# Hand-synchronised five-engine macaron block: latent attention between two half-weight quantised FFNs, software-pipelined over 16 batches

A Trainium2 kernel in raw Bass, reviewed for correctness before it was run.

## The reference

~~~python
import numpy as np
import jax
import jax.numpy as jnp
def _softmax(x, axis=-1):
    return jax.nn.softmax(x, axis=axis)
def _gelu(x):
    return jax.nn.gelu(x, approximate=True)
def _silu(x):
    return jax.nn.silu(x)
def _sigmoid(x):
    return jax.nn.sigmoid(x)
def _layernorm(x, axis=-1, eps=1e-05):
    m = jnp.mean(x, axis=axis, keepdims=True)
    v = jnp.var(x, axis=axis, keepdims=True)
    return (x - m) / jnp.sqrt(v + eps)
def _scatter_add(tgt, idx, src, axis=0):
    return tgt.at[idx].add(src)
def _segment_sum(src, seg, n):
    return jax.ops.segment_sum(src, seg, n)
kernel_name = 'mk_macaron_d1_jaxref_r8_867f2d'
def setup_inputs(seed: int=0):
    np.random.seed(seed)
    _w = jnp.asarray
    def _L0_attn_setup():
        import jax, jax.numpy as jnp
        import numpy as np
        B, L, D = (2, 256, 128)
        H, HD = (16, 64)
        LD = 32
        key = jax.random.key(seed)
        ks = jax.random.split(key, 6)
        s = lambda fan_in: 1.0 / np.sqrt(fan_in)
        x_bld = jax.random.normal(ks[0], (B, L, D), dtype=jnp.float32)
        Wq = jax.random.normal(ks[1], (D, H, HD), dtype=jnp.float32) * s(D)
        Wkv_down = jax.random.normal(ks[2], (D, LD), dtype=jnp.float32) * s(D)
        Wk_up = jax.random.normal(ks[3], (LD, H, HD), dtype=jnp.float32) * s(LD)
        Wv_up = jax.random.normal(ks[4], (LD, H, HD), dtype=jnp.float32) * s(LD)
        Wout = jax.random.normal(ks[5], (H, HD, D), dtype=jnp.float32) * s(H * HD)
        return {'x_bld': x_bld, 'Wq': Wq, 'Wkv_down': Wkv_down, 'Wk_up': Wk_up, 'Wv_up': Wv_up, 'Wout': Wout}
    _L0_attn_in = _L0_attn_setup()
    def _L0_ffn_setup():
        import jax, jax.numpy as jnp
        import numpy as np
        INT4_QMAX = 7.0
        def simulate_quantize_int4(w):
            scale = jnp.max(jnp.abs(w)) / INT4_QMAX
            q = jnp.clip(jnp.round(w / scale), -8.0, 7.0)
            return q * scale
        key = jax.random.key(seed)
        k_x, k_w, k_bias, k_a, k_b = jax.random.split(key, 5)
        d_in, features, rank = (128, 128, 16)
        x = jax.random.normal(k_x, (4, 1024, d_in), dtype=jnp.float32)
        kernel = jax.random.normal(k_w, (d_in, features), dtype=jnp.float32)
        bias = jax.random.normal(k_bias, (features,), dtype=jnp.float32)
        a = jax.random.normal(k_a, (d_in, rank), dtype=jnp.float32) * (1.0 / np.sqrt(d_in))
        b = jax.random.normal(k_b, (rank, features), dtype=jnp.float32) * 0.01
        return {'x': x, 'kernel': kernel, 'bias': bias, 'a': a, 'b': b}
    _L0_ffn_in = _L0_ffn_setup()
    _d = {'L0_attn_x_bld': _L0_attn_in['x_bld'], 'L0_attn_Wq': _L0_attn_in['Wq'], 'L0_attn_Wkv_down': _L0_attn_in['Wkv_down'], 'L0_attn_Wk_up': _L0_attn_in['Wk_up'], 'L0_attn_Wv_up': _L0_attn_in['Wv_up'], 'L0_attn_Wout': _L0_attn_in['Wout'], 'L0_ffn_kernel': _L0_ffn_in['kernel'], 'L0_ffn_bias': _L0_ffn_in['bias'], 'L0_ffn_a': _L0_ffn_in['a'], 'L0_ffn_b': _L0_ffn_in['b']}
    _x0 = _d['L0_attn_x_bld']
    _d['L0_attn_x_bld'] = jax.random.normal(jax.random.fold_in(jax.random.key(seed), 1), (16, 512, 128), dtype=_x0.dtype)
    del _x0
    return _d
def reference(L0_attn_x_bld, L0_attn_Wq, L0_attn_Wkv_down, L0_attn_Wk_up, L0_attn_Wv_up, L0_attn_Wout, L0_ffn_kernel, L0_ffn_bias, L0_ffn_a, L0_ffn_b):
    def _L0_attn_ref(x_bld, Wq, Wkv_down, Wk_up, Wv_up, Wout):
        import jax, jax.numpy as jnp
        import numpy as np
        B, L, D = (2, 256, 128)
        H, HD = (16, 64)
        LD = 32
        q_blhd = jnp.einsum('bld,dhk->blhk', x_bld, Wq)
        latent_bll = jnp.einsum('bld,dc->blc', x_bld, Wkv_down)
        k_blhd = jnp.einsum('blc,chk->blhk', latent_bll, Wk_up)
        v_blhd = jnp.einsum('blc,chk->blhk', latent_bll, Wv_up)
        attn = jnp.einsum('bqhd,bkhd->bhqk', q_blhd, k_blhd) / jnp.sqrt(jnp.asarray(HD, dtype=x_bld.dtype))
        l = x_bld.shape[1]
        mask = (jnp.arange(l)[None, :] <= jnp.arange(l)[:, None])[None, None]
        neg_inf = jnp.finfo(attn.dtype).min
        attn = jax.nn.softmax(jnp.where(mask, attn, neg_inf), axis=-1)
        y_blhd = jnp.einsum('bhqk,bkhd->bqhd', attn, v_blhd)
        return jnp.einsum('bqhd,hdo->bqo', y_blhd, Wout)
    def _L0_ffn_ref(x, kernel, bias, a, b):
        import jax, jax.numpy as jnp
        import numpy as np
        INT4_QMAX = 7.0
        def simulate_quantize_int4(w):
            scale = jnp.max(jnp.abs(w)) / INT4_QMAX
            q = jnp.clip(jnp.round(w / scale), -8.0, 7.0)
            return q * scale
        w = simulate_quantize_int4(kernel)
        y = jnp.einsum('bsd,df->bsf', x, w) + bias
        lora = jnp.einsum('bsr,rf->bsf', jnp.einsum('bsd,dr->bsr', x, a), b)
        return y + lora
    x = L0_attn_x_bld
    x = x + 0.5 * _L0_ffn_ref(_layernorm(x, axis=-1), L0_ffn_kernel, L0_ffn_bias, L0_ffn_a, L0_ffn_b)
    x = x + _L0_attn_ref(_layernorm(x, axis=-1), L0_attn_Wq, L0_attn_Wkv_down, L0_attn_Wk_up, L0_attn_Wv_up, L0_attn_Wout)
    x = x + 0.5 * _L0_ffn_ref(_layernorm(x, axis=-1), L0_ffn_kernel, L0_ffn_bias, L0_ffn_a, L0_ffn_b)
    return x
_drawn_inputs = setup_inputs
def setup_inputs(seed=0):
    import zlib
    import numpy as np
    out = dict(_drawn_inputs(seed))
    spreads = {}
    factors = {'L0_ffn_a': 8.0, 'L0_ffn_b': 8.0}
    for name, (base, spread) in spreads.items():
        noise = np.random.default_rng([zlib.crc32(name.encode()), seed]).standard_normal(out[name].shape)
        drawn = base * np.exp(spread * noise) if base else spread * noise
        out[name] = jnp.asarray(drawn.astype(out[name].dtype))
    for name, factor in factors.items():
        out[name] = (out[name] * factor).astype(out[name].dtype)
    return out
~~~

## The kernel

A first version; none has passed the check yet.

The kernel computes FFN, causal latent attention and FFN again for 16 batches of 512 tokens. It folds Wq·Wk and Wv·Wout into latent-space weights and the LoRA product into the int4-quantised FFN weight. Each round attends to batch t while it finds row maxima for t+1, prepares t+2 and finishes t-1, with parity buffers and semaphores as the only ordering. Scores use float32r matmuls on a high/low split of queries and keys, with the negated row maximum carried as a 97th contraction row.

~~~python
from contextlib import ExitStack
import concourse.bass as bass
from concourse import mybir
F32 = mybir.dt.float32
F32R = mybir.dt.float32r
ALU = mybir.AluOpType
ACT = mybir.ActivationFunctionType
AX = mybir.AxisListType
P = 128
B, L, D = 16, 512, 128
H, HD, LD = 16, 64, 32
RANK = 16
TT = L // P
HG = P // LD
G = H // HG
EPS = 1e-5
QMAX = 7.0
MASKED = -3.0e38
ROUND = 1.5 * 2.0 ** 23
KS = 3 * LD
KM = KS + 1
F_UNITS = 9
HALF = H // 2
PAIRS = HALF // 2 * TT
A_UNITS = 2 * (PAIRS + 1)
T_UNITS = 3
STEPS = G * TT
SCORES = STEPS * HG
DMA = 16
Q_DMAS = 3 * HG
def wait_batch(eng, sem, t, off, per, k):
    if isinstance(t, int):
        if t * per + off * per + k > 0:
            eng.wait_ge(sem, t * per + off * per + k)
    else:
        eng.wait_ge(sem, t * per + (off * per + k))
def nth(par):
    return DMA // 2, DMA - DMA // 2 * par
def units_of(s):
    first, n = 2, STEPS - 2
    return [] if s < first else list(range((s - first) * A_UNITS // n, (s - first + 1) * A_UNITS // n))
def macaron_block(nc, x, wq, wkv_down, wk_up, wv_up, wout, ffn_w, ffn_bias, ffn_a, ffn_b, out):
    ctx = ExitStack()
    with ctx:
        def sb(name, shape, dt=F32):
            return ctx.enter_context(nc.sbuf_tensor(name, shape, dt))
        def sem(name):
            return ctx.enter_context(nc.semaphore(name))
        x_tiles = x.rearrange("b (i p) d -> b p i d", p=P)
        out_tiles = out.rearrange("b (i p) d -> b p i d", p=P)
        wq_in = sb("wq_in", [P, H * HD])
        wk_in = sb("wk_in", [LD, H * HD])
        wv_in = sb("wv_in", [LD, H * HD])
        wout_in = sb("wout_in", [P, H // 2, D])
        wkv3 = sb("wkv3", [P, 3, LD])
        ffn_in = sb("ffn_in", [P, D])
        a_in = sb("a_in", [P, RANK])
        b_in = sb("b_in", [RANK, D])
        half_bias = sb("half_bias", [P, D])
        identity = sb("identity", [P, P])
        ones = sb("ones", [P, P])
        neg_half = sb("neg_half", [P, TT])
        corner = sb("corner", [P, 2, P])
        wq_t = sb("wq_t", [P, H // 2, D])
        wk_t = sb("wk_t", [P, H // 2, LD])
        wv_t = sb("wv_t", [P, H // 2, LD])
        a_t = sb("a_t", [RANK, P])
        w_query = sb("w_query", [P, H // 2, 2, LD])
        w_out = sb("w_out", [P, G, D])
        w_ffn = sb("w_ffn", [P, D])
        absmax = sb("absmax", [P, 4])
        quant = sb("quant", [P, 2, D])
        x_in = sb("x_in", [P, 2, TT, D])
        xb = sb("xb", [P, TT, D])
        x1 = sb("x1", [P, 2, TT, D])
        x1_back = sb("x1_back", [P, TT, D])
        x2 = sb("x2", [P, TT, D])
        x2b = sb("x2b", [P, TT, D])
        x3 = sb("x3", [P, TT, D])
        f_stats = sb("f_stats", [P, 2, TT, 6])
        f_mv = sb("f_mv", [P, 2, TT, 2])
        f_var = sb("f_var", [P, 2, TT])
        f_rstd = sb("f_rstd", [P, 2, TT])
        t_stats = sb("t_stats", [P, TT, 6])
        t_mv = sb("t_mv", [P, TT, 2])
        t_var = sb("t_var", [P, TT])
        t_rstd = sb("t_rstd", [P, TT])
        xn = sb("xn", [P, TT, D])
        xn_t = sb("xn_t", [P, L])
        xn3 = sb("xn3", [P, TT, D])
        xn3_t = sb("xn3_t", [P, L])
        q_high = sb("q_high", [P, G, L], F32R)
        q_low = sb("q_low", [P, G, L], F32R)
        lat_staged = sb("lat_staged", [P, TT, LD])
        keys_staged = sb("keys_staged", [KS, L], F32R)
        q_stack = [sb(f"q_stack{i}", [KM, H, L], F32R) for i in range(2)]
        keys = [sb(f"keys{i}", [KM, L], F32R) for i in range(2)]
        lat = [sb(f"lat{i}", [P, TT, LD]) for i in range(2)]
        neg_max = sb("neg_max", [P, H * TT])
        neg_max_t = [sb(f"neg_max_t{i}", [HALF * TT, P], F32R) for i in range(2)]
        probs = [sb(f"probs{i}", [P, HG, L]) for i in range(2)]
        den_inv = sb("den_inv", [P, L])
        y_norm = sb("y_norm", [P, G, L])
        banks = [ctx.enter_context(nc.psum_tensor(f"bank{i}", [P, L], F32)) for i in range(2, 8)]
        pair = ctx.enter_context(nc.psum_tensor("pair", [P, 2, L], F32))
        front, tail, score0, score1, y_bank, den_bank = banks
        scores = [score0, score1]
        w_loaded = sem("w_loaded")
        const_made = sem("const_made")
        w_pe = sem("w_pe")
        w_dve = sem("w_dve")
        w_chain = sem("w_chain")
        x_loaded = [sem("x_loaded0"), sem("x_loaded1")]
        xb_made = sem("xb_made")
        f_dve = sem("f_dve")
        f_moments = sem("f_moments")
        f_pool = sem("f_pool")
        f_rstd_made = sem("f_rstd_made")
        f_normed = sem("f_normed")
        f_full = sem("f_full")
        f_free = sem("f_free")
        qh_made = sem("qh_made")
        kh_made = sem("kh_made")
        x1_saved = [sem("x1_saved0"), sem("x1_saved1")]
        x1_loaded = sem("x1_loaded")
        q_stacked = [sem("q_stacked0"), sem("q_stacked1")]
        keys_landed = sem("keys_landed")
        lat_landed = sem("lat_landed")
        a_full = sem("a_full")
        a_masked = sem("a_masked")
        a_free = sem("a_free")
        max_landed = [sem("max_landed0"), sem("max_landed1")]
        s_full = sem("s_full")
        exp_done = sem("exp_done")
        p_ready = sem("p_ready")
        pv_done = sem("pv_done")
        y_inv = sem("y_inv")
        y_free = sem("y_free")
        t_dve = sem("t_dve")
        t_moments = sem("t_moments")
        t_pool = sem("t_pool")
        t_rstd_made = sem("t_rstd_made")
        x2b_made = sem("x2b_made")
        t_normed = sem("t_normed")
        t_full = sem("t_full")
        t_free = sem("t_free")
        out_stored = sem("out_stored")
        waits_passed = sem("waits_passed")
        def wait_batch_alone(eng, sem, t, off, per, k):
            wait_batch(eng, sem, t, off, per, k)
            eng.sem_inc(waits_passed, 1)
        def stages(t):
            known = isinstance(t, int)
            return [not known or 0 <= t + off < B for off in (0, 1, 2, -1)]
        LOOP_FROM, LOOP_TO = 2, B - 4
        def rounds(eng, one_round):
            for t in range(-2, LOOP_FROM):
                one_round(t, t % 2)
            with eng.Fori(LOOP_FROM, LOOP_TO, 2) as t:
                one_round(t, 0)
                one_round(t + 1, 1)
            for t in range(LOOP_TO, B + 1):
                one_round(t, t % 2)
        block = ctx.enter_context(nc.Block())
        @block.sync
        def _(sp):
            for dst, src in (
                (wq_in[:], wq.rearrange("d h k -> d (h k)")),
                (wk_in[:], wk_up.rearrange("c h k -> c (h k)")),
                (wv_in[:], wv_up.rearrange("c h k -> c (h k)")),
                (wout_in[:], wout.rearrange("(g e) k o -> (e k) g o", e=2)),
                (ffn_in[:], ffn_w), (a_in[:], ffn_a), (b_in[:], ffn_b),
                (wkv3[:, 0, :], wkv_down), (wkv3[:, 1, :], wkv_down), (wkv3[:, 2, :], wkv_down),
                (half_bias[:], ffn_bias.rearrange("(o f) -> o f", o=1).broadcast_to([P, D])),
            ):
                sp.dma_start(dst, src).then_inc(w_loaded, DMA)
            sp.dma_start(x_in[:, 0], x_tiles[0]).then_inc(x_loaded[0], DMA)
            def one_round(t, par):
                attend, top, prep, end = stages(t)
                if end:
                    wait_batch_alone(sp, x1_saved[1 - par], t, -1, *nth(1 - par))
                    wait_batch_alone(sp, t_free, t, -2, T_UNITS, 1)
                    sp.dma_start(x1_back[:], out_tiles[t - 1]).then_inc(x1_loaded, DMA)
                if not isinstance(t, int) or t + 3 < B:
                    wait_batch_alone(sp, f_normed, t, 1, 2, 1)
                    wait_batch_alone(sp, xb_made, t, 1, 1, 1)
                    sp.dma_start(x_in[:, 1 - par], x_tiles[t + 3]).then_inc(x_loaded[1 - par], DMA)
                if prep:
                    wait_batch_alone(sp, f_free, t, 2, F_UNITS, 2)
                    sp.dma_start(out_tiles[t + 2], x1[:, par]).then_inc(x1_saved[par], DMA)
                if end:
                    wait_batch_alone(sp, t_free, t, -1, T_UNITS, 3)
                    sp.dma_start(out_tiles[t - 1], x3[:]).then_inc(out_stored, DMA)
                def stack_queries(half):
                    wait_batch_alone(sp, f_free, t, 2, F_UNITS, 3 + 2 * (half + 1))
                    wait_batch_alone(sp, s_full, t, 0, SCORES, SCORES // 2 * (half + 1))
                    g0 = 2 * half
                    for e in range(HG):
                        for part, src in enumerate((q_high, q_high, q_low)):
                            dst = q_stack[par][part * LD:(part + 1) * LD, g0 * HG:(g0 + 2) * HG, :]
                            dst = dst.rearrange("c (g e) l -> c g e l", e=HG)[:, :, e, :]
                            sp.dma_start(dst.bitcast(F32), src[e * LD:(e + 1) * LD, g0:g0 + 2, :].bitcast(F32)).then_inc(q_stacked[half], DMA)
                def place_max(half):
                    wait_batch_alone(sp, a_free, t, 1, A_UNITS, (half + 1) * (PAIRS + 1))
                    dst = q_stack[1 - par][KS:KM, half * HALF:(half + 1) * HALF, :].rearrange("o h (i q) -> o (h i) q", q=P)
                    sp.dma_start(dst.bitcast(F32), neg_max_t[half][:].bitcast(F32)).then_inc(max_landed[half], DMA)
                if prep:
                    stack_queries(0)
                if top:
                    place_max(0)
                if prep:
                    wait_batch_alone(sp, f_free, t, 2, F_UNITS, 8)
                    wait_batch_alone(sp, s_full, t, 0, SCORES, SCORES)
                    sp.dma_start(keys[par][0:KS, :].bitcast(F32), keys_staged[:].bitcast(F32)).then_inc(keys_landed, DMA)
                    stack_queries(1)
                    wait_batch_alone(sp, f_free, t, 2, F_UNITS, 9)
                    wait_batch_alone(sp, pv_done, t, 0, STEPS, STEPS)
                    sp.dma_start(lat[par][:], lat_staged[:]).then_inc(lat_landed, DMA)
                if top:
                    place_max(1)
            rounds(sp, one_round)
            sp.wait_ge(out_stored, DMA * B)
            for saved in x1_saved:
                sp.wait_ge(saved, DMA * B // 2)
        @block.gpsimd
        def _(pool):
            nc.gpsimd.memset(identity[:], 0.0).then_inc(const_made, 1)
            nc.gpsimd.memset(ones[:], 1.0).then_inc(const_made, 1)
            nc.gpsimd.memset(neg_half[:], -0.5).then_inc(const_made, 1)
            nc.gpsimd.memset(corner[:], 0.0).then_inc(const_made, 1)
            pool.wait_ge(const_made, 6)
            nc.gpsimd.affine_select(out=identity[:], in_=identity[:], compare_op=ALU.not_equal, fill=1.0, base=0,
                                    pattern=[[-1, P]], channel_multiplier=1).then_inc(const_made, 1)
            nc.gpsimd.affine_select(out=corner[:], in_=corner[:], compare_op=ALU.is_ge, fill=MASKED, base=0,
                                    pattern=[[0, 2], [-1, P]], channel_multiplier=1).then_inc(const_made, 1)
            pool.wait_ge(w_dve, 1)
            def one_round(t, par):
                attend, top, prep, end = stages(t)
                def rstd(moments, per, k, off, mv, var, out_, chain, done):
                    wait_batch_alone(pool, moments, t, off, per, k)
                    nc.gpsimd.tensor_scalar(var, mv, EPS, None, ALU.add).then_inc(chain, 1)
                    wait_batch(pool, chain, t, off, per, k)
                    nc.gpsimd.tensor_tensor(out_, var, neg_half[:], ALU.pow).then_inc(done, 1)
                for s in range(STEPS):
                    if prep and s == 0:
                        wait_batch(pool, x_loaded[par], t, 2, *nth(par))
                        wait_batch(pool, f_free, t, 1, F_UNITS, 2)
                        nc.gpsimd.tensor_tensor(xb[:], x_in[:, par], half_bias[:, None, :].broadcast_to([P, TT, D]),
                                                ALU.add).then_inc(xb_made, 1)
                        rstd(f_moments, 2, 1, 2, f_mv[:, 0, :, 1], f_var[:, 0], f_rstd[:, 0], f_pool, f_rstd_made)
                    if attend:
                        n = min(P, L)
                        wait_batch_alone(pool, exp_done, t, 0, SCORES, HG * (s + 1))
                        diag = probs[s % 2][:, :, 0:n]
                        nc.gpsimd.affine_select(out=diag, in_=diag, compare_op=ALU.is_ge, fill=0.0, base=0,
                                                pattern=[[0, HG], [1, n]], channel_multiplier=-1).then_inc(p_ready, 1)
                    if end and s == 1:
                        rstd(t_moments, 1, 1, -1, t_mv[:, :, 1], t_var[:], t_rstd[:], t_pool, t_rstd_made)
                    if prep and s == 2:
                        rstd(f_moments, 2, 2, 2, f_mv[:, 1, :, 1], f_var[:, 1], f_rstd[:, 1], f_pool, f_rstd_made)
                    if end and s == 3:
                        wait_batch(pool, t_free, t, -1, T_UNITS, 1)
                        nc.gpsimd.tensor_tensor(x2b[:], x2[:], half_bias[:, None, :].broadcast_to([P, TT, D]),
                                                ALU.add).then_inc(x2b_made, 1)
            rounds(pool, one_round)
        @block.scalar
        def _(act):
            def one_round(t, par):
                attend, top, prep, end = stages(t)
                def exp(s, e):
                    n = L - P * (s % TT)
                    u = HG * s + e
                    wait_batch(act, s_full, t, 0, SCORES, u + 1)
                    if e == 0:
                        wait_batch(act, pv_done, t, 0, STEPS, s - 1)
                    nc.scalar.activation(probs[s % 2][:, e, 0:n], scores[u % 2][:, 0:n], ACT.Exp).then_inc(exp_done, 1)
                for s in range(STEPS):
                    if attend:
                        exp(s, 0)
                        exp(s, 1)
                    if top:
                        for v in units_of(s):
                            half, i = divmod(v, PAIRS + 1)
                            if i == PAIRS:
                                wait_batch(act, a_full, t, 1, A_UNITS, v + 1)
                                wait_batch(act, max_landed[half], t, 1, DMA, 0)
                                nc.scalar.activation(neg_max_t[half][:], pair[0:HALF * TT, 0, 0:P],
                                                     ACT.Copy).then_inc(a_free, 1)
                    if attend:
                        exp(s, 2)
                        exp(s, 3)
                    if end and s == 3:
                        wait_batch(act, t_full, t, -1, T_UNITS, 2)
                        nc.scalar.activation(xn3_t[:], tail[:], ACT.Copy).then_inc(t_free, 1)
                    if prep:
                        if s in (1, 4):
                            wait_batch(act, f_full, t, 2, F_UNITS, 1 if s == 1 else 3)
                            nc.scalar.activation(xn_t[:], front[:], ACT.Copy).then_inc(f_free, 1)
                        if 5 <= s < 5 + G:
                            g = s - 5
                            wait_batch(act, f_full, t, 2, F_UNITS, 4 + g)
                            wait_batch(act, q_stacked[g // 2], t, 2, Q_DMAS * DMA, 0)
                            nc.scalar.activation(q_high[:, g, :], front[:], ACT.Copy).then_inc(qh_made, 1)
                        if s == 9:
                            wait_batch(act, f_full, t, 2, F_UNITS, 8)
                            wait_batch(act, keys_landed, t, 2, DMA, 0)
                            nc.scalar.activation(keys_staged[:], front[0:KS, :], ACT.Copy).then_inc(kh_made, 1)
                        if s == 10:
                            wait_batch(act, f_full, t, 2, F_UNITS, 9)
                            wait_batch(act, lat_landed, t, 2, DMA, 0)
                            nc.scalar.activation(lat_staged[:].rearrange("p i c -> p (i c)"), front[:, 0:TT * LD],
                                                 ACT.Copy).then_inc(f_free, 1)
            rounds(act, one_round)
        @block.tensor
        def _(pe):
            pe.wait_ge(w_loaded, 11 * DMA)
            pe.wait_ge(const_made, 8)
            for j in range(H // 2):
                nc.tensor.transpose(pair[:, j // 4, (j % 4) * P:(j % 4 + 1) * P], wq_in[:, j * P:(j + 1) * P], identity[:])
                nc.tensor.transpose(front[:, j * LD:(j + 1) * LD], wk_in[:, j * P:(j + 1) * P], identity[0:LD, 0:LD])
                nc.tensor.transpose(tail[:, j * LD:(j + 1) * LD], wv_in[:, j * P:(j + 1) * P], identity[0:LD, 0:LD])
            nc.tensor.transpose(score0[0:RANK, 0:P], a_in[:], identity[:]).then_inc(w_pe, 1)
            pe.wait_ge(w_dve, 2)
            nc.tensor.transpose(score1[0:1, 0:P], absmax[:, 0:1], identity[:]).then_inc(w_pe, 1)
            nc.tensor.matmul(score0[:, 0:D], a_t[:], b_in[:], start=True, stop=True)
            for odd, (q_bank, o_bank) in enumerate(((front, y_bank), (tail, den_bank))):
                rows = slice(odd * HD, (odd + 1) * HD)
                for j in range(H // 2):
                    e, g = (2 * j + odd) % HG, (2 * j + odd) // HG
                    nc.tensor.matmul(q_bank[:, j * LD:(j + 1) * LD], wq_t[rows, j, :], wk_t[rows, j, :],
                                     start=True, stop=True)
                    last = nc.tensor.matmul(o_bank[e * LD:(e + 1) * LD, g * D:(g + 1) * D], wv_t[rows, j, :],
                                            wout_in[rows, j, :], start=True, stop=True)
            last.then_inc(w_pe, 1)
            pe.wait_ge(w_dve, 3)
            nc.tensor.matmul(score1[:, 0:1], ones[0:1, :], absmax[0:1, 2:3], start=True, stop=True).then_inc(w_pe, 1)
            pe.wait_ge(w_dve, 4)
            def one_round(t, par):
                attend, top, prep, end = stages(t)
                def score(s, e):
                    g, j = divmod(s, TT)
                    u = HG * s + e
                    if e == 0 and j == 0 and g % 2 == 0:
                        wait_batch(pe, max_landed[g // 2], t, 0, DMA, DMA)
                    wait_batch(pe, exp_done, t, 0, SCORES, u - 1)
                    nc.tensor.matmul(scores[u % 2][:, 0:L - P * j], keys[par][:, j * P:(j + 1) * P],
                                     q_stack[par][:, g * HG + e, j * P:L], start=True, stop=True).then_inc(s_full, 1)
                def weigh(s, bank, weights, ready):
                    g, j = divmod(s, TT)
                    if ready:
                        wait_batch(pe, p_ready, t, 0, STEPS, s + 1)
                        if s == 0:
                            wait_batch(pe, lat_landed, t, 0, DMA, DMA)
                        if j == 0:
                            wait_batch(pe, y_free, t, 0, G, g)
                    for e in range(HG):
                        last = nc.tensor.matmul(bank[e * LD:(e + 1) * LD, j * P:L], weights,
                                                probs[s % 2][:, e, 0:L - P * j], start=(j == 0), stop=(j == TT - 1))
                    return last
                def weigh_latents(s):
                    weigh(s, y_bank, lat[par][:, s % TT, :], True)
                def weigh_ones(s):
                    weigh(s, den_bank, ones[:, 0:LD], False).then_inc(pv_done, 1)
                def max_unit(v):
                    half, i = divmod(v, PAIRS + 1)
                    wait_batch(pe, a_free, t, 1, A_UNITS, v)
                    if i == PAIRS:
                        nc.tensor.transpose(pair[0:HALF * TT, 0, 0:P], neg_max[:, half * HALF * TT:(half + 1) * HALF * TT],
                                            identity[:]).then_inc(a_full, 1)
                        return
                    if i == 0:
                        wait_batch(pe, q_stacked[half], t, 1, Q_DMAS * DMA, Q_DMAS * DMA)
                        if half == 0:
                            wait_batch(pe, keys_landed, t, 1, DMA, DMA)
                    h, j = half * HALF + 2 * (i // TT), i % TT
                    n = P * (j + 1)
                    for k in range(2):
                        last = nc.tensor.matmul(pair[:, k, 0:n], q_stack[1 - par][0:KS, h + k, j * P:(j + 1) * P],
                                                keys[1 - par][0:KS, 0:n], start=True, stop=True)
                    last.then_inc(a_full, 1)
                def front_unit(u):
                    wait_batch(pe, f_free, t, 2, F_UNITS, u)
                    if u in (0, 2):
                        wait_batch(pe, f_normed, t, 2, 2, 1 + u // 2)
                        for i in range(TT):
                            last = nc.tensor.transpose(front[:, i * P:(i + 1) * P], xn[:, i, :], identity[:])
                    elif u == 1:
                        for i in range(TT):
                            last = nc.tensor.matmul(front[:, i * D:(i + 1) * D], xn_t[:, i * P:(i + 1) * P], w_ffn[:],
                                                    start=True, stop=True)
                    elif u < 7:
                        w = w_query[:, 2 * (u - 3):2 * (u - 2)].rearrange("p j e c -> p (j e c)")
                        last = nc.tensor.matmul(front[:], w, xn_t[:], start=True, stop=True)
                    elif u == 7:
                        last = nc.tensor.matmul(front[0:KS, :], wkv3[:].rearrange("p r c -> p (r c)"), xn_t[:],
                                                start=True, stop=True)
                    else:
                        for i in range(TT):
                            last = nc.tensor.matmul(front[:, i * LD:(i + 1) * LD], xn_t[:, i * P:(i + 1) * P],
                                                    wkv3[:, 0, :], start=True, stop=True)
                    last.then_inc(f_full, 1)
                def tail_unit(u):
                    wait_batch(pe, t_free, t, -1, T_UNITS, u)
                    if u == 0:
                        wait_batch(pe, y_free, t, -1, G, G)
                        for i in range(TT):
                            for g in range(G):
                                last = nc.tensor.matmul(tail[:, i * D:(i + 1) * D], y_norm[:, g, i * P:(i + 1) * P],
                                                        w_out[:, g, :], start=(g == 0), stop=(g == G - 1))
                    elif u == 1:
                        wait_batch(pe, t_normed, t, -1, 1, 1)
                        for i in range(TT):
                            last = nc.tensor.transpose(tail[:, i * P:(i + 1) * P], xn3[:, i, :], identity[:])
                    else:
                        for i in range(TT):
                            last = nc.tensor.matmul(tail[:, i * D:(i + 1) * D], xn3_t[:, i * P:(i + 1) * P], w_ffn[:],
                                                    start=True, stop=True)
                    last.then_inc(t_full, 1)
                for s in range(STEPS):
                    if attend:
                        score(s, 0)
                        score(s, 1)
                    if top:
                        for v in units_of(s):
                            max_unit(v)
                    if attend:
                        score(s, 2)
                        if s:
                            weigh_latents(s - 1)
                        score(s, 3)
                        if s:
                            weigh_ones(s - 1)
                    if end and s in (1, 3, 4):
                        tail_unit((1, 3, 4).index(s))
                    if prep and s in (1, 2) or prep and 4 <= s < 11:
                        front_unit(s - 1 if s < 3 else s - 2)
                if attend:
                    weigh_latents(STEPS - 1)
                    weigh_ones(STEPS - 1)
            rounds(pe, one_round)
        @block.vector
        def _(dve):
            nc.vector.memset(keys[0][KS:KM, :].bitcast(F32), 1.0).then_inc(const_made, 1)
            nc.vector.memset(keys[1][KS:KM, :].bitcast(F32), 1.0).then_inc(const_made, 1)
            dve.wait_ge(w_loaded, 11 * DMA)
            nc.vector.tensor_scalar(half_bias[:], half_bias[:], 0.5, None, ALU.mult).then_inc(w_dve, 1)
            nc.vector.tensor_reduce(absmax[:, 0:1], ffn_in[:], AX.X, ALU.max, apply_absolute_value=True)
            dve.wait_ge(w_pe, 1)
            nc.vector.tensor_copy(wq_t[:].rearrange("p (a j) d -> p a (j d)", a=2), pair[:])
            nc.vector.tensor_copy(wk_t[:].rearrange("p j c -> p (j c)"), front[:, 0:H // 2 * LD])
            nc.vector.tensor_copy(wv_t[:].rearrange("p j c -> p (j c)"), tail[:, 0:H // 2 * LD])
            nc.vector.tensor_copy(a_t[:], score0[0:RANK, 0:P]).then_inc(w_dve, 1)
            dve.wait_ge(w_pe, 2)
            chain = [0]
            def link(ins):
                chain[0] += 1
                ins.then_inc(w_chain, 1)
                dve.wait_ge(w_chain, chain[0])
            link(nc.vector.tensor_reduce(absmax[0:1, 1:2], score1[0:1, 0:P], AX.X, ALU.max))
            nc.vector.tensor_scalar(absmax[0:1, 2:3], absmax[0:1, 1:2], 1.0 / QMAX, None, ALU.mult).then_inc(w_dve, 1)
            dve.wait_ge(w_pe, 3)
            for odd, (q_bank, o_bank) in enumerate(((front, y_bank), (tail, den_bank))):
                nc.vector.tensor_scalar(w_query[:, :, odd, :], q_bank[:, 0:H // 2 * LD].rearrange("p (j c) -> p j c", c=LD),
                                        HD ** -0.5, None, ALU.mult)
                for e in (odd, odd + 2):
                    rows = slice(e * LD, (e + 1) * LD)
                    nc.vector.tensor_copy(w_out[rows].rearrange("p g o -> p (g o)"), o_bank[rows, :])
            dve.wait_ge(w_pe, 4)
            link(nc.vector.tensor_copy(absmax[:, 3:4], score1[:, 0:1]))
            link(nc.vector.reciprocal(absmax[:, 1:2], absmax[:, 3:4]))
            link(nc.vector.tensor_scalar(quant[:, 0], ffn_in[:], absmax[:, 1:2], ROUND, ALU.mult, ALU.add))
            link(nc.vector.tensor_scalar(quant[:, 1], quant[:, 0], -ROUND, QMAX, ALU.add, ALU.min))
            link(nc.vector.tensor_scalar(quant[:, 0], quant[:, 1], -QMAX - 1.0, absmax[:, 3:4], ALU.max, ALU.mult))
            link(nc.vector.tensor_tensor(quant[:, 1], score0[:, 0:D], quant[:, 0], ALU.add))
            nc.vector.tensor_scalar(w_ffn[:], quant[:, 1], 0.5, None, ALU.mult).then_inc(w_dve, 1)
            def one_round(t, par):
                attend, top, prep, end = stages(t)
                def moments(src, stats, mv, chain, per, k, off, done):
                    for i in range(TT):
                        last = nc.vector.bn_stats(stats[:, i, :], src[:, i, :])
                    last.then_inc(chain, 1)
                    wait_batch_alone(dve, chain, t, off, per, k)
                    for i in range(TT):
                        last = nc.vector.bn_aggr(mv[:, i, :], stats[:, i, :])
                    last.then_inc(done, 1)
                def normalise(dst, src, mv, rstd):
                    for i in range(TT):
                        last = nc.vector.tensor_scalar(dst[:, i, :], src[:, i, :], mv[:, i, 0:1], rstd[:, i:i + 1],
                                                       ALU.subtract, ALU.mult)
                    return last
                def max_unit(v):
                    half, i = divmod(v, PAIRS + 1)
                    if i == PAIRS:
                        return
                    h, j = half * HALF + 2 * (i // TT), i % TT
                    n = P * (j + 1)
                    k0 = n - P
                    wait_batch(dve, a_full, t, 1, A_UNITS, v + 1)
                    nc.vector.tensor_tensor(pair[:, :, k0:n], pair[:, :, k0:n], corner[:], ALU.add).then_inc(a_masked, 1)
                    wait_batch(dve, a_masked, t, 1, 2 * PAIRS, half * PAIRS + i + 1)
                    m = neg_max[:].rearrange("p (h i) -> p h i", i=TT)[:, h:h + 2, j]
                    nc.vector.tensor_reduce(m, pair[:, :, 0:n], AX.X, ALU.max, negate=True).then_inc(a_free, 1)
                def read_y(g):
                    wait_batch(dve, pv_done, t, 0, STEPS, TT * (g + 1))
                    if g == 0:
                        wait_batch(dve, t_full, t, -1, T_UNITS, 1)
                    nc.vector.reciprocal(den_inv[:], den_bank[:]).then_inc(y_inv, 1)
                    wait_batch(dve, y_inv, t, 0, G, g + 1)
                    nc.vector.tensor_tensor(y_norm[:, g, :], y_bank[:], den_inv[:], ALU.mult).then_inc(y_free, 1)
                for s in range(STEPS):
                    if top:
                        for v in units_of(s):
                            max_unit(v)
                    if attend and s and s % TT == 0:
                        read_y(s // TT - 1)
                    if end and s == 1:
                        wait_batch(dve, t_full, t, -1, T_UNITS, 1)
                        wait_batch(dve, x1_loaded, t, -1, DMA, DMA)
                        nc.vector.tensor_tensor(x2[:].rearrange("p i d -> p (i d)"), tail[:],
                                                x1_back[:].rearrange("p i d -> p (i d)"), ALU.add).then_inc(t_free, 1)
                        wait_batch(dve, t_free, t, -1, T_UNITS, 1)
                        moments(x2, t_stats, t_mv, t_dve, 1, 1, -1, t_moments)
                    if end and s == 3:
                        wait_batch(dve, t_rstd_made, t, -1, 1, 1)
                        normalise(xn3, x2, t_mv, t_rstd).then_inc(t_normed, 1)
                    if end and s == 4:
                        wait_batch(dve, t_full, t, -1, T_UNITS, 3)
                        wait_batch(dve, x2b_made, t, -1, 1, 1)
                        wait_batch(dve, out_stored, t, -1, DMA, 0)
                        nc.vector.tensor_tensor(x3[:].rearrange("p i d -> p (i d)"), tail[:],
                                                x2b[:].rearrange("p i d -> p (i d)"), ALU.add).then_inc(t_free, 1)
                    if prep:
                        if s == 0:
                            wait_batch(dve, x_loaded[par], t, 2, *nth(par))
                            moments(x_in[:, par], f_stats[:, 0], f_mv[:, 0], f_dve, 2, 1, 2, f_moments)
                        if s == 1:
                            wait_batch(dve, f_rstd_made, t, 2, 2, 1)
                            wait_batch(dve, f_full, t, 1, F_UNITS, 3)
                            normalise(xn, x_in[:, par], f_mv[:, 0], f_rstd[:, 0]).then_inc(f_normed, 1)
                        if s == 2:
                            wait_batch(dve, f_full, t, 2, F_UNITS, 2)
                            wait_batch(dve, xb_made, t, 2, 1, 1)
                            wait_batch(dve, x1_saved[par], t, 0, *nth(par))
                            nc.vector.tensor_tensor(x1[:, par].rearrange("p i d -> p (i d)"), front[:],
                                                    xb[:].rearrange("p i d -> p (i d)"), ALU.add).then_inc(f_free, 1)
                            wait_batch(dve, f_free, t, 2, F_UNITS, 2)
                            moments(x1[:, par], f_stats[:, 1], f_mv[:, 1], f_dve, 2, 2, 2, f_moments)
                        if s == 4:
                            wait_batch(dve, f_rstd_made, t, 2, 2, 2)
                            normalise(xn, x1[:, par], f_mv[:, 1], f_rstd[:, 1]).then_inc(f_normed, 1)
                        if 5 <= s < 5 + G:
                            g = s - 5
                            wait_batch(dve, qh_made, t, 2, G, g + 1)
                            nc.vector.tensor_tensor(q_low[:, g, :], front[:], q_high[:, g, :].bitcast(F32),
                                                    ALU.subtract).then_inc(f_free, 1)
                        if s == 9:
                            wait_batch(dve, kh_made, t, 2, 1, 1)
                            low = keys_staged[LD:2 * LD, :]
                            nc.vector.tensor_tensor(low, front[LD:2 * LD, :], low.bitcast(F32),
                                                    ALU.subtract).then_inc(f_free, 1)
                if attend:
                    read_y(G - 1)
            rounds(dve, one_round)
_INS = ['L0_attn_x_bld', 'L0_attn_Wq', 'L0_attn_Wkv_down', 'L0_attn_Wk_up', 'L0_attn_Wv_up', 'L0_attn_Wout',
        'L0_ffn_kernel', 'L0_ffn_bias', 'L0_ffn_a', 'L0_ffn_b']
_OUTS = [((16, 512, 128), 'float32')]
def kernel(**inputs):
    import numpy as _np
    import concourse.bacc as _bacc
    from concourse import mybir as _mybir
    from concourse.bass_utils import run_bass_kernel_spmd as _run
    nc = _bacc.Bacc("TRN2", target_bir_lowering=False, num_devices=1)
    arrays, args = {}, []
    for name in _INS:
        a = _np.ascontiguousarray(inputs[name])
        arrays[f"in_{name}_dram"] = a
        args.append(nc.dram_tensor(f"in_{name}_dram", a.shape, _mybir.dt.from_np(a.dtype), kind="ExternalInput").ap())
    for i, (shape, dtype) in enumerate(_OUTS):
        dt = _mybir.dt.from_np(_np.dtype(dtype))
        args.append(nc.dram_tensor(f"out_{i}_dram", shape, dt, kind="ExternalOutput").ap())
    macaron_block(nc, *args)
    r = _run(nc, [arrays], core_ids=[0])
    got = tuple(r.results[0][f"out_{i}_dram"] for i in range(len(_OUTS)))
    return got[0]
~~~

## The check

The check is the build for the chip, then a run in the instruction-level simulator with its race detector on. The run must end, and the outputs must be finite and agree with the reference within bounds. The ways it can end:

A. it passes
B. a data race: two accesses to the same memory (SBUF, PSUM or DRAM) that nothing orders, a PSUM bank conflict among them
C. a semaphore race: a wait that different increments can meet, or an increment or clear that is not ordered with a wait and can change what the wait sees
D. deadlock or hang: instructions wait on each other for ever, whether the build finds the cycle, the simulator stops, or the run times out
E. NaN or inf turns up in an output or on the way
F. wrong values: finite, but they differ from the reference by more than the check allows
G. a read of memory that was never written or still holds another tile's data, or an access out of bounds
H. the build refuses the kernel: no space, an operand or instruction that the hardware rules do not allow, or a check of the builder such as low-precision accumulation
I. the chip stops the program with an error

## The review, before the run

**Space.** The tensors add up to about 174 KiB per partition, 64 KiB of it `q_stack`. PSUM uses six single banks plus the two-bank `pair`, exactly eight. Both fit.

**Setup.** `const_made` reaches 6 only after four Pool and two Vector memsets, and 8 after both selects. The quantisation chain is linked step by step through `w_chain`. Even and odd heads use different row tiles but write different banks (`front`/`y_bank` against `tail`/`den_bank`), so no two row tiles meet in one bank. PE enters the rounds after `w_dve` 4, when every setup bank has been read.

**`front` and `f_free`.** Each batch makes nine increments: ACT units 0, 2 and 8, DVE units 1 and 3 to 7. `front_unit(u)` waits for `u`, so the two incrementing engines are serialised. DVE reads `front` for `q_low` only after `qh_made`, so ACT and DVE never share the bank.

**`pair` and `a_free`.** There are 17 increments per half, 34 per batch. `units_of` covers 0 to 33 over s=2..15. `max_unit(v)` waits for `v`, and the mask-to-reduce dependency waits on `a_masked`.

**Scores and probabilities.** Score `u` waits for `exp_done` of `u-1`, which frees the bank of `u-2`. `exp(s,0)` waits for `pv_done` of `s-1`, which frees `probs[s%2]`. Both hold across rounds because the counts run on.

**`y_bank` and `den_bank`.** The j=0 matmuls wait for `y_free`, which follows both reads. `start` at j=0 covers all 512 columns of one 32-partition quadrant. By the zero-region rule on the Trainium skill's "PSUM — Partial Sum Buffer" page, the other heads' bits survive. `y_norm` is rewritten only after `t_full` for batch t-1.

**Parity buffers.** Batch t+2 overwrites batch t's `q_stack` halves after `s_full` 32 and 64, `keys` after 64, and `lat` after `pv_done` 16. Maximum units read them one round earlier on the same in-order PE. `place_max` writes only row 96, while those units read rows 0 to 95.

**DMA semaphores.** Twelve DMAs share `q_stacked[half]`, and waiters take whole multiples of 192. ACT waits for the previous batch's total before rewriting `q_high`, so the next batch cannot fill an old count. `nth` gives 16 per same-parity batch: b=2 gives 32 and b=3 gives 32. `x1_saved[par]` is waited by DVE before the next save can start. The DRAM path x1 save, reload, x3 store is ordered by `x1_saved`, then `x1_loaded` through `t_free`.

**Deadlock.** At s=1, `tail_unit(0)` feeds x2 before `normalise` feeds `front_unit(0)`. At s=4, `read_y(0)` needs `weigh_ones(3)`, which precedes `tail_unit(2)` on PE. At s=8, PE transposes before `score(8,2)`, and ACT copies between `exp(8,1)` and `exp(8,2)`. SP's late `place_max(1)` is first needed at s=8 of the next round. No cycle appears. Rounds -2, -1, 14, 15 and 16 were checked with negative counts skipped.

**Numerics.** Masked diagonal entries may exceed the row maximum, but typical scores have unit scale, so `exp` stays finite before the select zeroes them. Rounding the maximum to float32r cancels in the softmax. Multiplying by a reciprocal instead of dividing can move a quantised weight only near a tie, with odds around one percent.

**Least trust.** `place_max` copies `[32, 128]` into a `[1, 32, 128]` view; the element counts agree but the ranks do not. Float32r matmul operands also arrive through DMAs and memsets bitcast to F32. The "DMA: Bandwidth & Descriptors" page says a float32r destination always casts, and casting is for GpSimd only, so the bitcast is needed on SP. A builder rule on either point would refuse the kernel. `ALU.pow` on Pool is a smaller doubt. No ordering fault was found.

A 0.62, B 0.07, C 0.04, D 0.05, E 0.02, F 0.05, G 0.02, H 0.12, I 0.01

Forecast: A.

## The result

The version passed the check.

## Why

The build, the simulator run and the race detector all accepted this version. No earlier try and no run with a part left out is shown. What follows is read from the code, and every slip named is not run.

**Score banks.** Score `u` writes `scores[u % 2]` after `wait_batch(pe, exp_done, t, 0, SCORES, u - 1)`, so exponentials 0 to u-2 have finished and the bank is free. With `u - 2` in that line, the matmul could write the bank that exponential u-2 still reads.

**The three shared banks.** Two engines increment each of `f_free`, `a_free` and `t_free`. PE opens unit `u` only at count `u`, so the two engines take turns. Per batch the counts are 9 (ACT 3, DVE 6), 34 (ACT 2, DVE 32) and 3 (ACT 1, DVE 2), which match `F_UNITS`, `A_UNITS` and `T_UNITS`.

**Order inside a DVE step.** At s=4, `units_of` gives units 4, 5 and 6. PE's code places `max_unit(5)` before `weigh_ones(3)`, and DVE's code places its `max_unit(4)` before `read_y(0)`. PE at `max_unit(5)` waits for the `a_free` increment of DVE's unit 4, and DVE gives it before it waits for `weigh_ones(3)`. If DVE ran `read_y` first, it would wait for `weigh_ones(3)` while PE, at the earlier `max_unit(5)`, waited for DVE's unit 4, and neither could move.

**Parity counts.** `nth` gives batch b a threshold of 8b+16 when b is even and 8b+8 when b is odd. Batches 0 and 1 therefore wait for 16, and batches 2 and 3 for 32. Without the `- DMA // 2 * par` term, batch 1 would wait for 24 on `x_loaded[1]`. DVE makes that wait in round -1, and the next increment is the load of batch 3, which SP issues in round 0 after batch 1's `f_normed`. That would hang.

**Staging buffers.** ACT rewrites `q_high` only after `wait_batch(act, q_stacked[g // 2], t, 2, Q_DMAS * DMA, 0)`, when all twelve DMAs of each earlier batch have landed. This protects the DMA source, and it also keeps a later batch's increments from completing an older count. `keys_staged`, `lat_staged` and `neg_max_t` have the same kind of wait.

**`xn` within one batch.** The second `normalise` overwrites `xn` with no direct wait on the first transposes. DVE's wait for `f_full` count 2 at s=2 implies that unit 0 has finished.

**DRAM.** `out` holds x1 for a while. SP reloads it after `x1_saved`. It stores x3 after `t_free` count 3, which follows DVE's wait on `x1_loaded`.

**Values.** The maxima use the same split products as the scores and enter as row 96 against ones. Any rounding of the maximum scales numerator and denominator alike. At j=0 the `start` matmul covers all 512 columns of one 32-partition quadrant, so the other three heads keep their partial sums.

**Builder rules.** The pass settles the doubts about the unequal ranks in `place_max`, the float32r operands fed through F32 bitcasts, and `ALU.pow` on Pool, at least for this build.

The evidence does not settle how close the outputs come to the bounds. Nor does it show which of the many waits are redundant, or whether `waits_passed`, which is incremented but never waited on, is needed.

## On a chip

The query and key split relies on ACT's copy into float32r rounding to values that the PE then takes unchanged; nothing shown says that the chip does as the simulator does. The Trainium skill's page "ScalarE: Activation LUTs" reports a measured exponential error of up to 165 ULP.

## The review in hindsight

The forecast was right. What decided it was counting each shared semaphore against its waits and following PE, ACT, DVE and SP in code order through the tight steps. The count of nine `f_free` increments and the `nth` examples are steps that would have exposed a slip.

There are gaps. The review gave `xn` no line, although its second write in a batch is protected only indirectly, through the `f_full` wait at s=2. It named the s=4 pairing of `read_y(0)` and `weigh_ones(3)`, but did not say that DVE must run its maximum units first. It checked the rounds at both ends without remarking on the `Fori` rounds 2 to 11, whose waits cannot be skipped. It also passed over `waits_passed`.

The 0.12 on H was a fair price for builder rules that reading could not settle.

## What to carry to other kernels

In a hand-synchronised pipeline, check for each semaphore with two incrementing engines that some third wait makes them take turns, or that every wait asks for a total which needs all of their increments, as with `const_made`, and, where the semaphore counts batches, that the increments per batch equal the multiplier in every wait. Where several DMAs share a semaphore, check that the source is rewritten only after the previous full total; a smaller count does not tell which bytes have landed. Follow the in-order engines through each step in code order, because swapping two blocks on one engine can close a cycle even when every count is right.
